# Rescheduling of the on-PE gather products, source one-hot builds and per-quad sums in the edge loop, with one PE tile fewer in the next-to-last block

A Trainium2 kernel in raw Bass, reviewed for correctness before it was run.

## The reference

~~~python
import numpy as np
import jax
import jax.numpy as jnp
def _softmax(x, axis=-1):
    return jax.nn.softmax(x, axis=axis)
def _gelu(x):
    return jax.nn.gelu(x, approximate=True)
def _silu(x):
    return jax.nn.silu(x)
def _sigmoid(x):
    return jax.nn.sigmoid(x)
def _layernorm(x, axis=-1, eps=1e-05):
    m = jnp.mean(x, axis=axis, keepdims=True)
    v = jnp.var(x, axis=axis, keepdims=True)
    return (x - m) / jnp.sqrt(v + eps)
def _scatter_add(tgt, idx, src, axis=0):
    return tgt.at[idx].add(src)
def _segment_sum(src, seg, n):
    return jax.ops.segment_sum(src, seg, n)
kernel_name = 'mk_gnn_resnorm_d1_gnn_r8_422397'
def setup_inputs(seed: int=0):
    np.random.seed(seed)
    _w = jnp.asarray
    def _rec_inputs():
        import jax
        import jax.numpy as jnp
        _gk = jax.random.key(seed)
        x = -6.415e-05 + 1 * jax.random.normal(jax.random.fold_in(_gk, 1), (1250, 512), jnp.float32)
        src = jax.random.randint(jax.random.fold_in(_gk, 2), (40000,), 0, 1250, jnp.int32)
        dst = jax.random.randint(jax.random.fold_in(_gk, 3), (40000,), 0, 1250, jnp.int32)
        _o = jnp.argsort(dst, stable=True)
        src = src[_o]
        dst = dst[_o]
        edge_weight1 = -0.00598325 + 0.997157 * jax.random.normal(jax.random.fold_in(_gk, 12), (40000, 1), jnp.float32)
        return (x, src, dst, edge_weight1)
    x, src, dst, edge_weight1 = _rec_inputs()
    def _L0_gnn_setup():
        import jax, jax.numpy as jnp
        import numpy as np
        N, D, E, L = (2500, 512, 20000, 4)
        BN_EPS = 1e-05
        def _gine_layer(x, src, dst, edge_attr, eps, We, be, W1, b1, gamma, beta, W2, b2):
            e = edge_attr @ We + be
            m = jax.nn.relu(x[src] + e)
            agg = jax.ops.segment_sum(m, dst, num_segments=x.shape[0])
            h = ((1.0 + eps) * x + agg) @ W1 + b1
            mu = jnp.mean(h, axis=0)
            var = jnp.mean(jnp.square(h - mu), axis=0)
            h = (h - mu) * jax.lax.rsqrt(var + BN_EPS) * gamma + beta
            h = jax.nn.relu(h)
            return jax.nn.relu(h @ W2 + b2)
        key = jax.random.key(seed)
        ks = jax.random.split(key, 10)
        x = jax.random.normal(ks[0], (N, D), dtype=jnp.float32)
        edge_index = jax.random.randint(ks[1], (2, E), 0, N, dtype=jnp.int64)
        edge_attr = jax.random.normal(ks[2], (E, 1), dtype=jnp.float32)
        s1 = 1.0 / np.sqrt(D)
        params = {'eps': jnp.zeros((L,), jnp.float32), 'We': jax.random.normal(ks[3], (L, 1, D), jnp.float32) * 1.0, 'be': jnp.zeros((L, D), jnp.float32), 'W1': jax.random.normal(ks[4], (L, D, D), jnp.float32) * s1, 'b1': jnp.zeros((L, D), jnp.float32), 'gamma': jnp.ones((L, D), jnp.float32), 'beta': jnp.zeros((L, D), jnp.float32), 'W2': jax.random.normal(ks[5], (L, D, D), jnp.float32) * s1, 'b2': jnp.zeros((L, D), jnp.float32)}
        return {'x': x, 'edge_index': edge_index, 'edge_attr': edge_attr, **params}
    _L0_gnn_all = _L0_gnn_setup()
    _L0_gnn_in = {k: v for k, v in _L0_gnn_all.items() if k in ('eps', 'We', 'be', 'W1', 'b1', 'gamma', 'beta', 'W2', 'b2')}
    del _L0_gnn_all
    return {'x': x, 'src': src, 'dst': dst, 'edge_weight1': edge_weight1, 'L0_gnn_eps': _L0_gnn_in['eps'], 'L0_gnn_We': _L0_gnn_in['We'], 'L0_gnn_be': _L0_gnn_in['be'], 'L0_gnn_W1': _L0_gnn_in['W1'], 'L0_gnn_b1': _L0_gnn_in['b1'], 'L0_gnn_gamma': _L0_gnn_in['gamma'], 'L0_gnn_beta': _L0_gnn_in['beta'], 'L0_gnn_W2': _L0_gnn_in['W2'], 'L0_gnn_b2': _L0_gnn_in['b2']}
def reference(x, src, dst, edge_weight1, L0_gnn_eps, L0_gnn_We, L0_gnn_be, L0_gnn_W1, L0_gnn_b1, L0_gnn_gamma, L0_gnn_beta, L0_gnn_W2, L0_gnn_b2):
    import jax
    import jax.numpy as jnp
    def _L0_gnn_ref(x, edge_index, edge_attr, eps, We, be, W1, b1, gamma, beta, W2, b2):
        import jax, jax.numpy as jnp
        import numpy as np
        N, D, E, L = (2500, 512, 20000, 4)
        BN_EPS = 1e-05
        def _gine_layer(x, src, dst, edge_attr, eps, We, be, W1, b1, gamma, beta, W2, b2):
            e = edge_attr @ We + be
            m = jax.nn.relu(x[src] + e)
            agg = jax.ops.segment_sum(m, dst, num_segments=x.shape[0])
            h = ((1.0 + eps) * x + agg) @ W1 + b1
            mu = jnp.mean(h, axis=0)
            var = jnp.mean(jnp.square(h - mu), axis=0)
            h = (h - mu) * jax.lax.rsqrt(var + BN_EPS) * gamma + beta
            h = jax.nn.relu(h)
            return jax.nn.relu(h @ W2 + b2)
        src, dst = (edge_index[0], edge_index[1])
        for l in range(L):
            x = _gine_layer(x, src, dst, edge_attr, eps[l], We[l], be[l], W1[l], b1[l], gamma[l], beta[l], W2[l], b2[l])
        return x
    edge_index = jnp.stack([src, dst])
    x = _layernorm(x + _L0_gnn_ref(x, edge_index, edge_weight1, L0_gnn_eps, L0_gnn_We, L0_gnn_be, L0_gnn_W1, L0_gnn_b1, L0_gnn_gamma, L0_gnn_beta, L0_gnn_W2, L0_gnn_b2), axis=-1)
    return x
_drawn_inputs = setup_inputs
def setup_inputs(seed=0):
    import zlib
    import numpy as np
    out = dict(_drawn_inputs(seed))
    spreads = {'L0_gnn_eps': (0.0, 2.0),
     'L0_gnn_be': (0.0, 0.1),
     'L0_gnn_b1': (0.0, 2.0),
     'L0_gnn_gamma': (1.0, 0.2),
     'L0_gnn_beta': (0.0, 0.1),
     'L0_gnn_b2': (0.0, 0.1)}
    factors = {}
    for name, (base, spread) in spreads.items():
        noise = np.random.default_rng([zlib.crc32(name.encode()), seed]).standard_normal(out[name].shape)
        drawn = base * np.exp(spread * noise) if base else spread * noise
        out[name] = jnp.asarray(drawn.astype(out[name].dtype))
    for name, factor in factors.items():
        out[name] = (out[name] * factor).astype(out[name].dtype)
    return out
~~~

## The kernel before

This version passed the check below.

Parts that the change does not touch are left out, as marked.

~~~python
import itertools
import numpy as np
import concourse.bass as bass
from concourse import mybir
from contextlib import ExitStack
def gnn_layers(nc, x_pad, src_t, src_late, dst_t, w_t, We, be, W1, W2, b2, vectors, eps, out):
    fp32 = mybir.dt.float32
    bf16 = mybir.dt.bfloat16
    fp32r = mybir.dt.float32r
    i32 = mybir.dt.int32
    u8 = mybir.dt.uint8
    ALU = mybir.AluOpType
    ACT = mybir.ActivationFunctionType
    P = 128
    L, D, _ = W1.shape
    C = D // P
    N = out.shape[0]
    BLOCKS = x_pad.shape[0] // P
    T_PAD = src_t.shape[1]
    EDGES = 32 * N
    WIN, RUN, MARGIN = 32, 4, 16
    PAIR = 16
    WINDOWS = PAIR // RUN
    STEP = 2 * PAIR
    HALF = P // 2
    T = -(-EDGES // P)
    LAST = T - (BLOCKS - 1) * STEP
    assert T_PAD == BLOCKS * STEP and STEP * P == P * EDGES // N
    QUADS = STEP // 4
    EPS = 1e-05
    TAIL = N - (BLOCKS - 1) * P + MARGIN
    WARM = 4
    GAP = 2
    GUARD = 2 * P
    PLACED = HALF + 2 * MARGIN
    table = nc.dram_tensor("node_table", (N + 1, D), fp32, kind="Internal").ap()
    def quads_of(pair, runs, tiles, sizes):
        window = [sum(j >= first for first in runs[1:]) for j in range(tiles)]
        turns = sorted(range(tiles), key=lambda j: (j - runs[window[j]], j))
        ends = np.cumsum(sizes)
        return [[(pair * PAIR + 4 * q + k, pair * PAIR + j, window[j]) for k, j in enumerate(turns[end - size:end])]
                for q, (size, end) in enumerate(zip(sizes, ends))]
    RUNS = list(range(0, PAIR, RUN))
    FULL = quads_of(0, RUNS, PAIR, [4] * 4) + quads_of(1, RUNS, PAIR, [4] * 4)
    PARTS = 2
    PRODUCTS = [(part, b) for part in range(PARTS) for b in range(BLOCKS)]
    SHORT = LAST - PAIR
    SHORT_RUNS = [-(-SHORT * g // WINDOWS) for g in range(WINDOWS)]
    FINAL = quads_of(0, RUNS, PAIR, [4] * 4) + quads_of(1, SHORT_RUNS, SHORT, [SHORT - 6, 3, 2, 1])
    W2_SLOT = STEP - 4
    FINAL[7] = [(W2_SLOT - 2 + k, tile, win) for k, (_, tile, win) in enumerate(FINAL[7])]
    assert all(slot < W2_SLOT for quad in FINAL for slot, _, _ in quad)
    assert len({slot for quad in FINAL for slot, _, _ in quad}) == LAST
    STEPS = [FULL] * (BLOCKS - 1) + [FINAL]
    BY_ROW = [1, 3, 5, 7, 8]
    ROW_TILE = STEP - 1
    AT_ONCE = 16
    ROW_BYTES = 4 * D
    ROW_GUARD, ROW_PIECE = 192, 32
    def pe_quads(l, i):
        if i == BLOCKS - 1:
            return (1, 4)
        if l == 0 and i < 4:
            return (3, 6 if i in BY_ROW else 7) if i else (4, 7)
        if i == 0:
            return (4, 7)
        if i == BLOCKS - 2:
            return (1, 3, 5, 6) if l else (1, 5)
        if i in BY_ROW:
            return (1, 3, 5, 6) if l or i > BLOCKS // 2 else (1, 3, 5)
        return (1, 3, 5, 7) if l else (1, 5, 7)
    ON_PE = [[{STEPS[i][q][-1][1] for q in pe_quads(l, i)} for i in range(BLOCKS)] for l in range(L)]
    PE_TILES = [[(i, q) for i in range(BLOCKS) for q in pe_quads(l, i)] for l in range(L)]
    BY_TILE = sorted((STEPS[i][q][-1][1], i % 2, i, q) for i, q in PE_TILES[-1])
    COLUMNS = {(i, q): k for k, (_, _, i, q) in enumerate(BY_TILE)}
    assert all(place in COLUMNS for tiles in PE_TILES for place in tiles)
    ORDER = [BLOCKS - 1] + list(range(BLOCKS - 1))
    ZERO_ROW = N
    EARLY = [(6, [13, 12]), (7, [11, 10, 3]), (8, [0, 1, 2]), (9, [4, 5, 6, 7])]
    WRITTEN = [written for written, _ in EARLY] + [BLOCKS]
    SLOT_TILE = {slot: (tile, q) for q, quad in enumerate(FULL) for slot, tile, _ in quad}
    EARLY_TILES = {SLOT_TILE[slot][0] for _, slots in EARLY for slot in slots}
    EARLY_COLUMNS, GROUP_COLUMNS = {}, []
    for _, slots in EARLY:
        first = len(COLUMNS) + len(EARLY_COLUMNS)
        for slot in sorted(slots):
            EARLY_COLUMNS[slot] = len(COLUMNS) + len(EARLY_COLUMNS)
        GROUP_COLUMNS.append((first, first + len(slots)))
    ALL_COLUMNS = len(COLUMNS) + len(EARLY_COLUMNS)
    MISSING = {slot: ORDER[written:] for written, slots in EARLY for slot in slots}
    ADD_ORDER = [3, 0, 1, 2, 4, 5, 6, 7, 10, 11, 12, 13]
    ONEHOT_AT = {3: (1, 0), 0: (1, 3), 1: (1, 5), 2: (1, 7), 4: (1, 9), 10: (0, 0), 11: (0, 3), 12: (0, 6),
                 5: (1, 0), 6: (1, 1), 7: (1, 2), 13: (1, 3)}
    AGAIN = [5, 6, 7, 13]
    ONEHOT_ORDER = [slot for slot in ADD_ORDER if slot not in AGAIN] + AGAIN
    EARLY_QUADS = {0: ADD_ORDER[:4], 1: ADD_ORDER[4:8], 2: ADD_ORDER[8:10], 3: ADD_ORDER[10:]}
    assert all(SLOT_TILE[slot][1] == q for q, slots in EARLY_QUADS.items() for slot in slots)
    assert not any(set(quads) & set(EARLY_QUADS) for quads in [pe_quads(L - 1, 0)])
    PE_DONE = [sum(len(tiles) for tiles in PE_TILES[:l]) for l in range(L + 1)]
    def shares_of(l):
        shares, done = {}, 0 if l else -1
        for k, (i, q) in enumerate(PE_TILES[l]):
            due = QUADS * i + q - 2
            places = range(done + 1, due + 1)
            cuts = [len(PRODUCTS) * m // len(places) for m in range(len(places) + 1)]
            for place, a, z in zip(places, cuts, cuts[1:]):
                shares[place] = (k, PRODUCTS[a:z])
                if k > 1:
                    bank_read = PE_TILES[l][k - 2]
                    assert place >= QUADS * bank_read[0] + bank_read[1]
            done = due
        return shares
    SHARES = [shares_of(l) for l in range(L)]
    FROM_X = (0, 1, 2, 3, QUADS - 1)
    ELSEWHERE = [[ON_PE[l][i] | (EARLY_TILES if l and i == 0 else set()) | ({ROW_TILE} if i in BY_ROW else set())
                  for i in range(BLOCKS)] for l in range(L)]
    LANDINGS = [[[16 * sum(tile not in ELSEWHERE[l][i] for _, tile, _ in quad) for quad in STEPS[i]]
                 for i in range(BLOCKS)] for l in range(L)]
    def tiles_of(quads, h):
        tiles = [t for q in quads[4 * h:4 * h + 4] for t in q]
        windows = [[t for t in tiles if t[2] == win] for win in range(WINDOWS)]
        return tiles, [w[0] for w in windows], [w[-1] for w in windows]
    ctx = ExitStack()
    with ctx:
        def sb(name, shape, dt=fp32):
            return ctx.enter_context(nc.sbuf_tensor(name, shape, dt))
        def sem(name):
            return ctx.enter_context(nc.semaphore(name))
        rows = sb("rows", [P, STEP, D])
        onehot = sb("onehot", [P, 2, PAIR, WIN])
        x_now = sb("x_now", [P, BLOCKS, D])
        table_parts = sb("table_parts", [P, PARTS, BLOCKS, D], fp32r)
        src_bc = sb("src_bc", [P, len(COLUMNS), P], mybir.dt.float16)
        src_cols = sb("src_cols", [P, ALL_COLUMNS])
        early_rest = sb("early_rest", [P, len(ADD_ORDER)])
# ... lines 136 to 156 left out
        EACH = len(EARLY_COLUMNS) // C
        def early_bc(a, z):
            assert a // EACH == (z - 1) // EACH
            guard = hT[:, a // EACH, 0:EACH * P // 2].bitcast(mybir.dt.float16)
            return guard.rearrange("q (b p) -> q b p", p=P)[:, a % EACH:a % EACH + z - a, :]
# ... lines 162 to 175 left out
        ident = sb("ident", [P, P])
        place = sb("place", [P, 3, P + PLACED])
        ones = early(0, C * P + T_PAD, P)
        node = sb("node", [P, BLOCKS])
# ... lines 180 to 208 left out
        def pb(name, shape):
            return ctx.enter_context(nc.psum_tensor(name, shape, fp32))
# ... lines 211 to 221 left out
        def place0(i, n=PLACED):
            return place[:, i % 3, 0:n]
        def place1(i, a, z):
            return place[:, i % 3, P + a:P + z]
        x_loaded = [sem(f"x_loaded{k}") for k in range(BLOCKS // 2)]
        dst_loaded = sem("dst_loaded")
# ... lines 228 to 254 left out
        src_onehot_ready = sem("src_onehot_ready")
        tile_gathered = sem("tile_gathered")
        hi_ready = sem("hi_ready")
        lo_ready = sem("lo_ready")
# ... lines 259 to 277 left out
        added_loaded = sem("added_loaded")
        landed = [sem(f"landed{q}") for q in range(QUADS)]
        v_ready = [sem(f"v_ready{q}") for q in range(QUADS)]
        quad_summed = [sem(f"quad_summed{q}") for q in range(QUADS)]
        onehot_ready = sem("onehot_ready")
        pair_copied = [sem(f"pair_copied{h}") for h in range(2)]
# ... lines 284 to 334 left out
        def rest_of_last(l):
            return y_ps[len(PE_TILES[l]) % 2][:, 0:D // 2].rearrange("p (c n) -> p c n", n=P)
        def sums_of(c, l, i):
            return rest_of_last(l)[:, c - C // 2, :] if i == BLOCKS - 1 and c >= C // 2 else uT_ps[:, c, :]
        def last_h(c):
            return [h_ps[:, 0, :], pair_ps[0][:, 0:P], pair_ps[1][:, 0:P], uT_ps[:, 0, :]][c]
        SLOW_SUMS = 8
# ... lines 342 to 346 left out
        WRITES = 16 * sum(len(real_rows(b)) for b in range(BLOCKS))
# ... lines 348 to 352 left out
        VECTORS, ADDED = 16 * 2, 16 * 2
# ... lines 354 to 357 left out
        SPREAD = [(k, min(k + C, len(COLUMNS))) for k in range(0, len(COLUMNS), C)]
        SPREAD += [(k, k + EACH) for k in range(len(COLUMNS), ALL_COLUMNS, EACH)]
        SPREADS = len(SPREAD)
        HALVES = [slice(0, D // 2), slice(D // 2, D)]
        def y_half(h):
            return y_ps[(BLOCKS - 1 + h) % 3][:, HALVES[h]]
        GROUPS = [slice(0, 1), slice(1, 2), slice(2, C)]
        LAG = 4
        AHEAD = 3
        HR_ORDER = [(m, c) for g in GROUPS for m in range(AHEAD) for c in range(C)[g]]
# ... lines 368 to 469 left out
        def _(pool):
# ... lines 471 to 478 left out
            nc.gpsimd.memset(hT[:, :, 0:GUARD], 0.0).then_inc(cleared, 1)
            def gather_quad(q, l, i, source, places):
                for slot, tile, _ in STEPS[i][q]:
                    if tile in ELSEWHERE[l][i]:
                        continue
                    t = STEP * i + tile
                    nc.gpsimd.indirect_dma_start(
                        rows[:, slot, :], None, source,
                        bass.IndirectOffsetOnAxis(places[:, t:t + 1], 0)).then_inc(landed[q], 16)
            pool.wait_ge(src_loaded, 16)
            pool.wait_ge(src_padded_ready, 1)
# ... lines 490 to 511 left out
            for k, b in enumerate(ORDER):
                staged_in[(STEP // 2 + b) // 4] = k + 1
            staged_in = {q: max(n for p, n in staged_in.items() if p <= q) for q in staged_in}
            with pool.If(slow == 0):
                for l in range(L):
# ... lines 517 to 519 left out
                    for i in range(BLOCKS):
                        for q in range(QUADS):
                            if l == 0 and i == 0 and q in FROM_X:
                                continue
# ... lines 524 to 540 left out
        def _(act):
# ... lines 542 to 580 left out
            def slow_scale_u(n, i):
                act.wait_ge(block_summed, n + 1)
                nc.scalar.copy(w_sum_cur[:, :], w_sum[:, bass.ds(i, 1)])
                nc.scalar.activation(u[:, :], x_now[:, bass.ds(i, 1), :].rearrange("p o d -> p (o d)"),
                                     ACT.Identity, scale=eps1[:, 0:1]).then_inc(u_scaled, 1)
            def copy_pair(h, n, summed, value):
                act.wait_ge(block_summed, n + 1)
                act.wait_ge(summed, value)
                nc.scalar.copy(pair_sb[:, h, :], pair_ps[h][:, :]).then_inc(pair_copied[h], 1)
            def finish_block(n):
# ... lines 591 to 652 left out
            def dense(l):
# ... lines 654 to 661 left out
                def bn_relus(m):
                    for k, (place, c) in enumerate(HR_ORDER):
                        if place == m or m == 0 and place < AHEAD:
                            if k == 0:
                                std_of(0)
                            for g, f in enumerate(GROUPS):
# ... lines 668 to 670 left out
                                if g + 1 < len(GROUPS) and k == AHEAD * f.start + (AHEAD - 1) * (f.stop - f.start):
                                    std_of(g + 1)
                            bn_relu(ORDER[place], c)
                def prepare_layer():
                    act.wait_ge(We_loaded, 16 * (l + 2))
# ... lines 676 to 720 left out
        def _(dve):
            done = [0]
            def then_wait(ins):
                done[0] += 1
                ins.then_inc(prep, 1)
                dve.wait_ge(prep, done[0])
            nc.vector.memset(ones[:, :], 1.0)
            nc.vector.memset(eps_col[:, :], EPS)
# ... lines 729 to 746 left out
            def window_begins(a, z, run):
                first = base_ps[:, a:z].rearrange("p (r k) -> p r k", k=run)[:, :, 0:1]
                return first.to_broadcast([P, (z - a) // run, run])
            def local_of(a, z, run):
                return nc.vector.tensor_tensor(
                    local_all[:, a:z].rearrange("p (r k) -> p r k", k=run),
                    row_all[:, a:z].rearrange("p (r k) -> p r k", k=run), window_begins(a, z, run), ALU.subtract)
            local_of(0, whole, RUN)
            for g, (a, z) in enumerate(zip(SHORT_RUNS, SHORT_RUNS[1:] + [T_PAD - whole])):
                last = local_of(whole + a, whole + z, z - a)
            then_wait(last)
            then_wait(nc.vector.scalar_tensor_tensor(rest[:, :], local_all[:, :], 0.0, rest[:, :], ALU.is_lt, ALU.add))
            nc.vector.scalar_tensor_tensor(rest[:, :], local_all[:, :], float(WIN - 1), rest[:, :],
                                           ALU.is_gt, ALU.add, accum_out=bad[:, :]).then_inc(bad_counted, 1)
            def make_onehot(to, at, tiles):
                return nc.vector.tensor_tensor(
                    to, cols_ps[:, 0:WIN].unsqueeze(1).to_broadcast([P, tiles, WIN]),
                    local_all[:, at:at + tiles].unsqueeze(2).to_broadcast([P, tiles, WIN]), ALU.is_equal)
            def make_src_onehot(l, k):
                at = COLUMNS[PE_TILES[l][k]]
                nc.vector.tensor_tensor(
                    src_onehot[:, k % 2, :, :], node_ps.unsqueeze(2).to_broadcast([P, BLOCKS, P]),
                    src_column(at).to_broadcast([P, BLOCKS, P]),
                    ALU.is_equal).then_inc(src_onehot_ready, 1)
            def early_bank(e):
                return [uT_ps[:, :, :].rearrange("p c n -> p (c n)"), h_ps[:, :, :].rearrange("p c n -> p (c n)"),
                        y_ps[0][:, :], y_ps[1][:, :]][e % 4]
            def make_early_onehot(slot):
                (buffer, at), blocks, k = ONEHOT_AT[slot], len(MISSING[slot]), EARLY_COLUMNS[slot]
                nc.vector.tensor_tensor(
                    src_onehot[:, buffer, at:at + blocks, :],
                    node[:, MISSING[slot][0]:MISSING[slot][-1] + 1].unsqueeze(2).to_broadcast([P, blocks, P]),
                    src_column(k).to_broadcast([P, blocks, P]), ALU.is_equal).then_inc(early_onehot_ready, 1)
            def add_early(l, e):
                slot = ADD_ORDER[e]
                dve.wait_ge(early_landed[slot], 16 * l)
                dve.wait_ge(early_gathered, len(ADD_ORDER) * (l - 1) + e + 1)
                nc.vector.tensor_tensor(rows[:, slot, :], early_bank(e), rows[:, slot, :],
                                        ALU.add).then_inc(early_added, 1)
            def make_early_src():
                first = len(COLUMNS)
                for g, (a, z) in enumerate(GROUP_COLUMNS):
                    low = P * ORDER[WRITTEN[g]] - MARGIN
                    last = nc.vector.tensor_scalar(early_rest[:, a - first:z - first], src_cols[:, a:z], float(low),
                                                   float(ZERO_ROW), ALU.is_ge, ALU.mult)
                last.then_inc(early_chain, 1)
                dve.wait_ge(early_chain, 1)
                nc.vector.scalar_tensor_tensor(early_rest[:, :], src_cols[:, first:], float(P * (BLOCKS - 1) - MARGIN),
                                               early_rest[:, :], ALU.is_lt, ALU.mult).then_inc(early_chain, 1)
                dve.wait_ge(early_chain, 2)
                nc.vector.tensor_tensor(early_src[:, :], src_cols[:, first:], early_rest[:, :],
                                        ALU.max).then_inc(early_src_ready, 1)
            def make_place(i):
                nc.vector.tensor_scalar(place0(i, P), cols_ps, target[:, 2 * i:2 * i + 1], None, ALU.is_equal)
                nc.vector.tensor_scalar(place1(i, 0, PLACED), cols_ps[:, 0:PLACED], target[:, 2 * i + 1:2 * i + 2], None,
                                        ALU.is_equal).then_inc(place_ready, 1)
            first = 0
            while first < len(BY_TILE):
                tile, _, i, q = BY_TILE[first]
                steps = 1
                while BY_TILE[first + steps:first + steps + 1] and BY_TILE[first + steps][0::2] == (tile, i + 2 * steps):
                    steps += 1
                k, t = COLUMNS[i, q], STEP * i + tile
                nc.vector.tensor_copy(src_cols[:, k:k + steps], src_all[:, t:t + 2 * STEP * (steps - 1) + 1:2 * STEP])
                first += steps
            for slot, k in EARLY_COLUMNS.items():
                tile = SLOT_TILE[slot][0]
# ... lines 814 to 825 left out
            for g, at in enumerate(windows):
                nc.vector.tensor_scalar(target[at, 0:2 * BLOCKS - 1], base_ps[at, RUNS[g]:whole:PAIR],
                                        place_in[at, 0:1], None, ALU.add)
                first = whole + SHORT_RUNS[g]
                last = nc.vector.tensor_scalar(target[at, 2 * BLOCKS - 1:2 * BLOCKS], base_ps[at, first:first + 1],
                                               place_in[at, 0:1], None, ALU.add)
            then_wait(last)
# ... lines 833 to 853 left out
            dve.wait_ge(row_numbers_loaded, 16 * len(BY_ROW))
            places = hT[0:len(BY_ROW), :, ROW_GUARD:ROW_GUARD + ROW_PIECE].bitcast(i32)
            nc.vector.tensor_scalar(places, places, float(ROW_BYTES), None, ALU.mult).then_inc(row_places_ready, 1)
            dve.wait_ge(staged, BLOCKS)
            dve.wait_ge(We_ready, 1)
# ... lines 859 to 866 left out
            def messages(q, l, i):
                dve.wait_ge(landed[q], landed_count(q, l, i))
                if l == 0 and i == 0 and q in FROM_X:
# ... lines 870 to 872 left out
                    last.then_inc(be_added, 1)
                    dve.wait_ge(be_added, FROM_X.index(q) + 1)
                for slot, tile, _ in STEPS[i][q]:
                    t = STEP * i + tile
                    We_of, row = We_ps[:, :], rows[:, slot, :]
                    if tile in ON_PE[l][i]:
                        k = PE_TILES[l].index((i, q))
                        dve.wait_ge(tile_gathered, PE_DONE[l] + k + 1)
                        We_of, row = We_bc[:, :], y_ps[k % 2][:, :]
                    if i in BY_ROW and tile == ROW_TILE:
                        m = BY_ROW.index(i)
                        dve.wait_ge(rows_landed[m % 2], rows_count(l, m))
                        row = row_buffers[m % 2][:, :]
                    last = nc.vector.scalar_tensor_tensor(rows[:, slot, :], We_of, negw_all[:, t:t + 1], row,
                                                          ALU.mult, ALU.max)
                last.then_inc(v_ready[q], 1)
            def finish_u(n, weight, ready):
# ... lines 890 to 922 left out
                last.then_inc(bn_ready, 1)
            def kept_stats(i):
                for c in range(C):
                    last = nc.vector.bn_stats(stats[:, c, i, :], hT[:, c, P * i:P * (i + 1)])
                return last
            def edge_step(l, i):
                n = BLOCKS * l + i
                for h in range(2):
                    dve.wait_ge(quad_summed[4 * h + 3], n + 1)
                    tiles = SHORT if i == BLOCKS - 1 and h == 1 else PAIR
                    make_onehot(onehot[:, h, 0:tiles, :], STEP * i + h * PAIR, tiles).then_inc(onehot_ready, 1)
                    for q in range(4 * h, 4 * h + 4):
                        if l and i == 0:
                            if q == 0:
                                add_early(l, 0)
                                for slot in AGAIN[:3]:
                                    make_early_onehot(slot)
                                add_early(l, 1)
                                add_early(l, 2)
                                make_early_onehot(AGAIN[3])
                                add_early(l, 3)
                            if q in EARLY_QUADS:
                                summed = sum(len(slots) for p, slots in EARLY_QUADS.items() if p <= q)
                                dve.wait_ge(early_added, len(ADD_ORDER) * (l - 1) + summed)
                        messages(q, l, i)
                        if l and i == 0 and q == 0:
                            for e in range(4, 8):
                                add_early(l, e)
                        if l and i == 0 and q == 1:
                            for e in range(8, 12):
                                add_early(l, e)
                            make_src_onehot(l, 0)
                            make_src_onehot(l, 1)
                        if l == 0 and i == 4 and q == 1:
                            make_early_src()
                        if i == 4 and q == 3:
                            negate_gamma(l)
                        if q in pe_quads(l, i):
                            k = PE_TILES[l].index((i, q)) + 2
                            if k < len(PE_TILES[l]):
                                make_src_onehot(l, k)
                        if q == 0 and l == 0 and i == 0:
                            w_onehots(0)
                            make_place(0)
                        if q == 1 and l == 0 and i == 0:
                            dve.wait_ge(src_bc_ready, SPREADS)
                            make_src_onehot(l, 0)
                        if q == 2 and l == 0 and i == 0:
                            make_src_onehot(l, 1)
                        if q == (3 if i < BLOCKS - 1 else 2) and l == 0:
                            keep_w(i).then_inc(w_sum_ready, 1)
                            dve.wait_ge(w_sum_ready, i + 1)
                        if i > 2 and q == (4 if i < BLOCKS - 1 else 7):
                            dve.wait_ge(h_copied, n)
                            kept_stats(i - 1)
                        if q == 5 and i < BLOCKS - 1 and l == 0:
                            w_onehots(i + 1)
                        if q == (6 if i < BLOCKS - 1 else 2):
                            finish_u(n, w_sum[:, i:i + 1], u_ready)
                        if q == 6 and i < BLOCKS - 1:
                            dve.wait_ge(block_summed, n + 1)
                            make_place(i + 1)
                        if q == 7 and i == BLOCKS - 1:
                            dve.wait_ge(h_copied, n + 1)
                            kept_stats(i)
# ... lines 988 to 1022 left out
            def slow_edges(l):
                sums = rows[:, SLOW_SUMS:SLOW_SUMS + BLOCKS, :]
                if l == 0:
                    dve.wait_ge(src_bc_ready, SPREADS)
                    make_src_onehot(l, 0)
                dve.wait_ge(lo_ready, BLOCKS * (l + 1))
                for q in FROM_X:
# ... lines 1030 to 1037 left out
                with dve.Fori(0, T) as t:
                    k0 = (2 + BLOCKS) * (T * l + t)
                    dve.wait_ge(slow_landed, 16 * (T * l + t + 1))
                    nc.vector.scalar_tensor_tensor(rows[:, 0, :], We_ps[:, :], negw_one[:, 0:1], rows[:, 0, :],
                                                   ALU.mult, ALU.max).then_inc(slow_chain, 1)
                    dve.wait_ge(slow_chain, k0 + 1)
                    nc.vector.scalar_tensor_tensor(rows[:, 1, :], We_ps[:, :], negw_one[:, 0:1], rows[:, 0, :],
# ... lines 1045 to 1071 left out
            def dense(l):
# ... lines 1073 to 1077 left out
                def add_b2_half(b, h):
                    summed, added = (half_summed, half_added) if h == 0 else (y_summed, y_added)
                    count = l + 1 if h == 0 else BLOCKS * (l + 1)
                    dve.wait_ge(summed, count)
                    nc.vector.tensor_tensor(y_stage(b)[:, HALVES[h]], y_half(h), b2_bc[:, HALVES[h]],
                                            ALU.add).then_inc(added, 1)
                    dve.wait_ge(added, count)
                if l == L - 1:
# ... lines 1086 to 1091 left out
                    for k, b in enumerate(ORDER):
# ... lines 1093 to 1098 left out
                        nc.vector.scalar_tensor_tensor(table_stage(b), y_stage(b), 0.0, x_now[:, b, :],
                                                       ALU.max, ALU.add).then_inc(ln_chain, 1)
                        dve.wait_ge(ln_chain, 2 * k + 1)
                        nc.vector.bn_stats(ln_stats[:, b, :], table_stage(b)).then_inc(ln_chain, 1)
# ... lines 1103 to 1107 left out
                else:
                    for k, b in enumerate(ORDER):
                        if k < BLOCKS - 1:
                            add_b2(k, b)
                            nc.vector.scalar_tensor_tensor(table_stage(b), y_stage(b), 0.0, be_bc[:, :],
                                                           ALU.max, ALU.add).then_inc(staged, 1)
                        else:
                            for h, f in enumerate(HALVES):
                                add_b2_half(b, h)
                                nc.vector.scalar_tensor_tensor(
                                    table_stage(b)[:, f], y_stage(b)[:, f], 0.0, be_bc[:, f],
                                    ALU.max, ALU.add).then_inc(staged if h else half_staged, 1)
                        if k:
                            lo_part(dve, nc.vector, k - 1, BLOCKS * (l + 1), lo_ready)
# ... lines 1122 to 1137 left out
        def _(pe):
# ... lines 1139 to 1167 left out
                        j = tile - h * PAIR
                        last = nc.tensor.matmul(w_ps[WIN * win:WIN * (win + 1), 3 * h:3 * h + 3],
                                                onehot_bf(h)[:, j, :], w_parts_cur[:, tile, :],
                                                start=t in firsts, stop=t in lasts)
                    last.then_inc(w_summed[h], 1)
            def place_w(b):
                pe.wait_ge(w_copied, 2 * b + 2)
                pe.wait_ge(place_ready, b + 1)
                nc.tensor.matmul(w_sum_ps, place0(b, P), pair_w[:, 0, :], start=True, stop=False, skip_group_check=True)
                if b:
                    nc.tensor.matmul(w_sum_ps[0:PLACED - HALF, :], place1(b - 1, HALF, PLACED), pair_w[:, 2, :],
                                     start=False, stop=False, skip_group_check=True)
                nc.tensor.matmul(w_sum_ps[HALF:P, :], place1(b, 0, HALF), pair_w[:, 1, :],
                                 start=False, stop=True, skip_group_check=True).then_inc(w_placed, 1)
            def sum_quad(q, l, i):
                h, quad = q // 4, STEPS[i][q]
                _, firsts, lasts = tiles_of(STEPS[i], h)
                pe.wait_ge(v_ready[q], BLOCKS * l + i + 1)
                for t in quad:
                    slot, tile, win = t
                    last = nc.tensor.matmul(pair_ps[h][WIN * win:WIN * (win + 1), :],
                                            onehot[:, h, tile - h * PAIR, :], rows[:, slot, :],
                                            start=t in firsts, stop=t in lasts)
                last.then_inc(quad_summed[q], 1)
            def sums_behind(q, l, i):
                apart = l and i == 0 and q < 4 or i == BLOCKS - 1 and q >= 4
                return [q] if apart else [q - 1, q] if q % 2 else []
            def edge_step(l, i):
                n = BLOCKS * l + i
                final = i == BLOCKS - 1
                for q in range(QUADS):
                    if q % 4 == 0:
                        pe.wait_ge(pair_copied[q // 4], n + 1)
                        pe.wait_ge(onehot_ready, 2 * n + q // 4 + 1)
                    for summed in sums_behind(q, l, i):
                        sum_quad(summed, l, i)
                    if l and i == 0 and q < 2:
                        make_early_rows(l, 8 + 2 * q)
                        make_early_rows(l, 9 + 2 * q)
                    if 0 < i:
                        if q == 0:
                            open_block(n - 1, l, i - 1, True)
                            add_first_pair(n - 1, l, i - 1)
                        if q == (1 if final else 2):
                            close_block(n - 1, i - 1)
                        if q == (2 if final else 3):
                            product_h(n - 1, l, i - 1)
                    gather_share(l, QUADS * i + q)
                    if q == 0 and l == 0 and i == 0:
                        sum_w(0)
                    if q == 1 and l == 0:
                        place_w(i)
                    if q == 3 and final:
                        open_block(n, l, i, True)
                    if q == 4 and final:
                        add_first_pair(n, l, i)
                    if q == 6 and not final and l == 0:
                        sum_w(i + 1)
            def gather_share(l, place):
                k, products = SHARES[l].get(place, (0, []))
                if not products:
                    return
                if products[0] == PRODUCTS[0]:
                    pe.wait_ge(src_onehot_ready, PE_DONE[l] + k + 1)
                    if k == 0:
                        pe.wait_ge(lo_ready, BLOCKS * (l + 1))
# ... lines 1234 to 1236 left out
                if products[-1] == PRODUCTS[-1]:
                    last.then_inc(tile_gathered, 1)
            def early_bank(e):
                return [uT_ps[:, :, :].rearrange("p c n -> p (c n)"), h_ps[:, :, :].rearrange("p c n -> p (c n)"),
                        y_ps[0][:, :], y_ps[1][:, :]][e % 4]
            def make_early_rows(l, e):
                slot = ADD_ORDER[e]
                buffer, at = ONEHOT_AT[slot]
                pe.wait_ge(early_onehot_ready, len(ADD_ORDER) * (l - 1) + ONEHOT_ORDER.index(slot) + 1)
                if e == 2:
                    pe.wait_ge(half_added, l)
# ... lines 1248 to 1252 left out
                for m, b, part in products:
                    if e == 0 and part == 0:
                        pe.wait_ge(lo_ready, BLOCKS * l + ORDER.index(b) + 1)
                    last = nc.tensor.matmul(early_bank(e), src_onehot[:, buffer, at + m, :], table_parts[:, part, b, :],
                                            start=(m, part) == (0, 0), stop=(m, b, part) == products[-1])
                last.then_inc(early_gathered, 1)
            def open_block(n, l, i, pairs):
# ... lines 1260 to 1262 left out
                for c, f in enumerate(chunks):
                    to = sums_of(c, l, i) if pairs else uT_ps[:, c, :]
                    last = nc.tensor.matmul(to, u[:, f], ident[:, :],
                                            start=(c == 0 or pairs and i == BLOCKS - 1 and c == C // 2),
                                            stop=not pairs, is_transpose=True, skip_group_check=True)
                if not pairs:
# ... lines 1269 to 1296 left out
            def product_last(n, l, i):
# ... lines 1298 to 1300 left out
                pe.wait_ge(w_sum_ready, min(i + 2, BLOCKS))
                for c, first, end in ((0, 0, 2), (1, 0, 2), (0, 2, C), (1, 2, C), (2, 0, C), (3, 0, C)):
                    if (c, first) == (0, 2):
                        pe.wait_ge(uT_copied, n + 2)
                    for k in range(first, end):
                        last = nc.tensor.matmul(last_h(c), W1_sb[:, k, c * P:(c + 1) * P], uT[:, k, :],
                                                start=(k == 0), stop=(k == C - 1), skip_group_check=True)
# ... lines 1308 to 1325 left out
            def edges(l):
# ... lines 1327 to 1332 left out
                for i in range(BLOCKS):
                    edge_step(l, i)
                idle_products(y_ps[1 - len(PE_TILES[l]) % 2][:, :], GAP)
                close_last(BLOCKS * l + i, l, i)
                product_last(BLOCKS * l + i, l, i)
# ... lines 1338 to 1379 left out
def kernel(**inputs):
    import concourse.bacc as bacc
    from concourse.bass_utils import run_bass_kernel_spmd
    P, STEP, MARGIN = 128, 32, 16
    x = np.asarray(inputs["x"])
    N, D = x.shape
# ... lines 1386 to 1396 left out
    L = W1.shape[0]
# ... lines 1398 to 1412 left out
    args = [nc.dram_tensor(name, a.shape, mybir.dt.from_np(a.dtype), kind="ExternalInput").ap()
            for name, a in arrays.items()]
    out = nc.dram_tensor("out", (N, D), mybir.dt.float32, kind="ExternalOutput").ap()
# ... lines 1416 to 1419 left out
~~~

## The change

The change aims to have each PE-gathered tile ready well before the Vector engine needs it. `shares_of` now finishes a tile's products about five quads ahead of use where possible, starting only after the tile two before it in the same bank has been consumed. The Vector engine builds the next source one-hot before a quad's messages rather than after them, and the PE sums every quad in its own place instead of in twos. One tile of block `BLOCKS - 2` returns to the DMA gather in layers 1 to 3, so the earlier schedule fits.

~~~diff
--- before.py
+++ after.py
@@ -64,9 +64,9 @@
             return (3, 6 if i in BY_ROW else 7) if i else (4, 7)
         if i == 0:
             return (4, 7)
         if i == BLOCKS - 2:
-            return (1, 3, 5, 6) if l else (1, 5)
+            return (1, 3, 5) if l else (1, 5)
         if i in BY_ROW:
             return (1, 3, 5, 6) if l or i > BLOCKS // 2 else (1, 3, 5)
         return (1, 3, 5, 7) if l else (1, 5, 7)
     ON_PE = [[{STEPS[i][q][-1][1] for q in pe_quads(l, i)} for i in range(BLOCKS)] for l in range(L)]
@@ -99,17 +99,18 @@
     PE_DONE = [sum(len(tiles) for tiles in PE_TILES[:l]) for l in range(L + 1)]
     def shares_of(l):
         shares, done = {}, 0 if l else -1
         for k, (i, q) in enumerate(PE_TILES[l]):
-            due = QUADS * i + q - 2
-            places = range(done + 1, due + 1)
+            used = QUADS * i + q
+            first = done + 1
+            if k > 1:
+                first = max(first, QUADS * PE_TILES[l][k - 2][0] + PE_TILES[l][k - 2][1])
+            done = max(first + 1, used - 5)
+            assert done <= used - 2
+            places = range(first, done + 1)
             cuts = [len(PRODUCTS) * m // len(places) for m in range(len(places) + 1)]
             for place, a, z in zip(places, cuts, cuts[1:]):
                 shares[place] = (k, PRODUCTS[a:z])
-                if k > 1:
-                    bank_read = PE_TILES[l][k - 2]
-                    assert place >= QUADS * bank_read[0] + bank_read[1]
-            done = due
         return shares
     SHARES = [shares_of(l) for l in range(L)]
     FROM_X = (0, 1, 2, 3, QUADS - 1)
     ELSEWHERE = [[ON_PE[l][i] | (EARLY_TILES if l and i == 0 else set()) | ({ROW_TILE} if i in BY_ROW else set())
@@ -767,8 +768,13 @@
                 nc.vector.tensor_tensor(
                     src_onehot[:, k % 2, :, :], node_ps.unsqueeze(2).to_broadcast([P, BLOCKS, P]),
                     src_column(at).to_broadcast([P, BLOCKS, P]),
                     ALU.is_equal).then_inc(src_onehot_ready, 1)
+            def next_src_onehot(l, i, q):
+                k = PE_TILES[l].index((i, q))
+                if k + 2 < len(PE_TILES[l]):
+                    dve.wait_ge(tile_gathered, PE_DONE[l] + k + 1)
+                    make_src_onehot(l, k + 2)
             def early_bank(e):
                 return [uT_ps[:, :, :].rearrange("p c n -> p (c n)"), h_ps[:, :, :].rearrange("p c n -> p (c n)"),
                         y_ps[0][:, :], y_ps[1][:, :]][e % 4]
             def make_early_onehot(slot):
@@ -943,8 +949,10 @@
                                 add_early(l, 3)
                             if q in EARLY_QUADS:
                                 summed = sum(len(slots) for p, slots in EARLY_QUADS.items() if p <= q)
                                 dve.wait_ge(early_added, len(ADD_ORDER) * (l - 1) + summed)
+                        if i and q in pe_quads(l, i):
+                            next_src_onehot(l, i, q)
                         messages(q, l, i)
                         if l and i == 0 and q == 0:
                             for e in range(4, 8):
                                 add_early(l, e)
@@ -956,12 +964,10 @@
                         if l == 0 and i == 4 and q == 1:
                             make_early_src()
                         if i == 4 and q == 3:
                             negate_gamma(l)
-                        if q in pe_quads(l, i):
-                            k = PE_TILES[l].index((i, q)) + 2
-                            if k < len(PE_TILES[l]):
-                                make_src_onehot(l, k)
+                        if i == 0 and q in pe_quads(l, i):
+                            next_src_onehot(l, i, q)
                         if q == 0 and l == 0 and i == 0:
                             w_onehots(0)
                             make_place(0)
                         if q == 1 and l == 0 and i == 0:
@@ -1188,20 +1194,16 @@
                     last = nc.tensor.matmul(pair_ps[h][WIN * win:WIN * (win + 1), :],
                                             onehot[:, h, tile - h * PAIR, :], rows[:, slot, :],
                                             start=t in firsts, stop=t in lasts)
                 last.then_inc(quad_summed[q], 1)
-            def sums_behind(q, l, i):
-                apart = l and i == 0 and q < 4 or i == BLOCKS - 1 and q >= 4
-                return [q] if apart else [q - 1, q] if q % 2 else []
             def edge_step(l, i):
                 n = BLOCKS * l + i
                 final = i == BLOCKS - 1
                 for q in range(QUADS):
                     if q % 4 == 0:
                         pe.wait_ge(pair_copied[q // 4], n + 1)
                         pe.wait_ge(onehot_ready, 2 * n + q // 4 + 1)
-                    for summed in sums_behind(q, l, i):
-                        sum_quad(summed, l, i)
+                    sum_quad(q, l, i)
                     if l and i == 0 and q < 2:
                         make_early_rows(l, 8 + 2 * q)
                         make_early_rows(l, 9 + 2 * q)
                     if 0 < i:
~~~

## The check

The check is the build for the chip, then a run in the instruction-level simulator with its race detector on. The run must end, and the outputs must be finite and agree with the reference within bounds. The ways it can end:

A. it passes
B. a data race: two accesses to the same memory (SBUF, PSUM or DRAM) that nothing orders, a PSUM bank conflict among them
C. a semaphore race: a wait that different increments can meet, or an increment or clear that is not ordered with a wait and can change what the wait sees
D. deadlock or hang: instructions wait on each other for ever, whether the build finds the cycle, the simulator stops, or the run times out
E. NaN or inf turns up in an output or on the way
F. wrong values: finite, but they differ from the reference by more than the check allows
G. a read of memory that was never written or still holds another tile's data, or an access out of bounds
H. the build refuses the kernel: no space, an operand or instruction that the hardware rules do not allow, or a check of the builder such as low-precision accumulation
I. the chip stops the program with an error

## The review, before the run

Numbers used: BLOCKS = 10, QUADS = 8, L = 4, T = 313, LAST = 25, SHORT = 9. A place is 8·i + q.

**PSUM banks `y_ps[k % 2]` (highest risk).** Gather k overwrites what `messages` read for tile k−2. The old order came from the one-hot being built after `messages`; for i > 0 that is gone. The new order has two parts. `first` is at least the use place of k−2, and `sum_quad(q, l, i)` now runs at every place ahead of `gather_share`. It does `pe.wait_ge(v_ready[q], BLOCKS * l + i + 1)`. The PE tile is the last of its quad, so that increment comes from the instruction that reads the bank. Closed.

For k = 0 and 1 in later layers, `make_src_onehot(l, 0)` and `(l, 1)` still follow `add_early` 8 to 11, which drain `y_ps`.

**`src_onehot[:, k % 2]`.** The build for k+2 waits `tile_gathered >= PE_DONE[l] + k + 1`, so the last product of gather k has finished reading. Builds stay in order k = 0, 1, 2…, one increment each. The PE wait of `PE_DONE[l] + k + 1` still matches.

**The assert `done <= used - 2`.**
- Layer 0 places run 0–1, 2–3, 4–6, 7–9, 11–14, 15–18, 19–22, 23–25, 27–28, 30–32, 33–34 and 37–38. The tight one is (7,6): used 62, places 59–60, limit 60.
- Layers 1–3 start 1–2 (limit 2), 3–4, 5–6, 7–8, 9–10, 11–12 (limit 12).
- Every (odd block, 6) tile lands exactly on its limit: 28 of 28, 44 of 44, 60 of 60.
- Block 8 gives 61–62, 63–64, 65–66; block 9 gives 67–68 and 69–71.

No place is shared by two tiles, and each range has at least two places.

**Deadlock.** Each gather ends at least two places before the `sum_quad` that needs it. For i > 0 the one-hot for k precedes the messages of tile k−2, which the PE has already waited for. In block 0 it follows those messages with no PE-dependent wait between except the one on `tile_gathered`, which those messages have already passed.

Even quads are now summed one place sooner. Vector waits before those messages point back: `keep_w` needs `place_w` at place 1, `kept_stats` needs `product_h` at place 3 of the block before, `make_place` needs the close at place 2. In block 0 of layer 0 the PE waits for v_ready[0], then for the one-hot built after messages(1); neither needs a later PE place.

**Pair banks and `onehot`.** The waits on `pair_copied` and `onehot_ready` still precede quads 0 and 4. Window start and stop flags follow the same quad order.

**Tile count.** Layers 1–3 go from 36 to 35 tiles; layer 0 stays at 25. `rest_of_last` becomes `y_ps[1]`, the bank of tile (9,1), consumed before `open_block` at q = 3. `idle_products` takes `y_ps[0]`, consumed at q = 4. Layer 0 already ran with this parity.

**Columns.** COLUMNS is 35 and SPREAD still has 9 + 4 entries, the ninth with three columns; `min(k + C, len(COLUMNS))` allows for it. All layer 0 tiles are in COLUMNS. The run copies lose only the single (8,6) entry.

**DMA counts.** `ELSEWHERE` and `LANDINGS` derive from `ON_PE`, so (8,6) goes from 48 to 64 on both sides.

**Numerics.** One tile moves from split-part products to an exact row gather. No loss.

**Least trust.** `make_src_onehot` reads `node_ps`, whose bank is not shown. Earlier gather completion lets that read overlap more PE work in layer 0. The Trainium skill's PSUM page says that two engines on one bank and quadrant collide even at different columns. However, the old code already left this read unordered with `place_w(4)`: the one-hot at (4,1) had no wait against it. It was likewise unordered with `sum_w(3)` at (2,6). The old version passed, so a shared bank is unlikely. The hidden spread code with a three-column group is the second doubt.

A 85%, B 5%, C 1%, D 4%, E 0.5%, F 1.5%, G 1%, H 1.5%, I 0.5%.
Forecast: A.

## The result

The version passed the check. It also gave the right result on a Trainium2 chip.

## An earlier try

An earlier version of this change failed with a data race:

~~~text
PsumBankConflict: PSUM bank conflict (core 0): PE WRITE(y_ps1) and the earlier DVE READ(y_ps1) both use PSUM bank 6, partitions 0-31, and nothing orders them: the earlier instruction is DVE instruction #294 and engine PE is only synchronized with DVE instructions through #290. Two engines may not access one 2048-byte PSUM bank within the same 32-partition quadrant at the same time, reads included and whether or not their bytes overlap (here partitions 0-127 on DVE and 0-127 on PE): the bank is one single-ported RAM per partition and the hardware does not arbitrate. On trn2 the NEFF runs to completion and NRT reports TRAINIUM_NC_ERROR_TYPE_PSUM_COLLISION (NRT_EXEC_COMPLETED_WITH_ERR, code 1004), a colliding read can return corrupted data and a colliding Activation or DVE write is mostly dropped; measured for every pairing of a PE write, an Activation read or write and a DVE read or write in one block, clean across quadrants and across banks. Order the two with a semaphore wait, or put them on different banks. (neuron-cc's scheduler fences such pairs, in a pass concourse does not run; Tile serializes the accesses to each PSUM bank.)
[cut]
~~~

From that version to this one:

~~~diff
--- before.py
+++ after.py
@@ -59,19 +59,19 @@
     ROW_GUARD, ROW_PIECE = 192, 32
     def pe_quads(l, i):
         if i == BLOCKS - 1:
             return (1, 4)
         if l == 0 and i < 4:
             return (3, 6 if i in BY_ROW else 7) if i else (4, 7)
         if i == 0:
             return (4, 7)
         if i == BLOCKS - 2:
-            return (1, 3, 5, 6) if l else (1, 5)
+            return (1, 3, 5) if l else (1, 5)
         if i in BY_ROW:
             return (1, 3, 5, 6) if l or i > BLOCKS // 2 else (1, 3, 5)
         return (1, 3, 5, 7) if l else (1, 5, 7)
     ON_PE = [[{STEPS[i][q][-1][1] for q in pe_quads(l, i)} for i in range(BLOCKS)] for l in range(L)]
     PE_TILES = [[(i, q) for i in range(BLOCKS) for q in pe_quads(l, i)] for l in range(L)]
     BY_TILE = sorted((STEPS[i][q][-1][1], i % 2, i, q) for i, q in PE_TILES[-1])
     COLUMNS = {(i, q): k for k, (_, _, i, q) in enumerate(BY_TILE)}
     assert all(place in COLUMNS for tiles in PE_TILES for place in tiles)
     ORDER = [BLOCKS - 1] + list(range(BLOCKS - 1))
@@ -1189,30 +1189,26 @@
                 h, quad = q // 4, STEPS[i][q]
                 _, firsts, lasts = tiles_of(STEPS[i], h)
                 pe.wait_ge(v_ready[q], BLOCKS * l + i + 1)
                 for t in quad:
                     slot, tile, win = t
                     last = nc.tensor.matmul(pair_ps[h][WIN * win:WIN * (win + 1), :],
                                             onehot[:, h, tile - h * PAIR, :], rows[:, slot, :],
                                             start=t in firsts, stop=t in lasts)
                 last.then_inc(quad_summed[q], 1)
-            def sums_behind(q, l, i):
-                apart = l and i == 0 and q < 4 or i == BLOCKS - 1 and q >= 4
-                return [q] if apart else [q - 1, q] if q % 2 else []
             def edge_step(l, i):
                 n = BLOCKS * l + i
                 final = i == BLOCKS - 1
                 for q in range(QUADS):
                     if q % 4 == 0:
                         pe.wait_ge(pair_copied[q // 4], n + 1)
                         pe.wait_ge(onehot_ready, 2 * n + q // 4 + 1)
-                    for summed in sums_behind(q, l, i):
-                        sum_quad(summed, l, i)
+                    sum_quad(q, l, i)
                     if l and i == 0 and q < 2:
                         make_early_rows(l, 8 + 2 * q)
                         make_early_rows(l, 9 + 2 * q)
                     if 0 < i:
                         if q == 0:
                             open_block(n - 1, l, i - 1, True)
                             add_first_pair(n - 1, l, i - 1)
                         if q == (1 if final else 2):
                             close_block(n - 1, i - 1)
~~~

## Which parts matter

Each of these was run through the same check:

- the change without its part at lines 68 to 68 (from `return (1, 3, 5, 6) if l else (1, 5)`) of the kernel before: passed the check
- the change without its part at lines 103 to 104 (from `due = QUADS * i + q - 2`) of the kernel before: deadlocked ("DeadlockException: Deadlock detected! / simulate(): machine quiescent with 15 timeline(s) still parked — deadlock: /   core 0 I-12052: parked on SemWait { wait: SyncWait { sync_type: semaphore, id: 202, ant_name: Some("quad_summed7"), wait_mode: sem_ge_imm, wait_value: Some(2), wait_reg: None }, receive_overhead_ns: 8 }")

## Why

**Bank `y_ps[k % 2]`.** Vector reads gather k in `messages`; the PE refills the same bank with gather k+2. The version before built the one-hot for k+2 after those messages, so `src_onehot_ready` ordered the refill. For `i > 0` the new code builds it ahead of `messages(q, l, i)`, and that order is gone.

Two lines together replace it. `first = max(first, QUADS * PE_TILES[l][k - 2][0] + PE_TILES[l][k - 2][1])` keeps the refill from starting before the place where tile k−2 is used. At that place `sum_quad(q, l, i)` stands ahead of `gather_share` and waits on `v_ready[q]`. The PE tile is last in its quad, so the increment comes from the instruction that reads the bank.

**What the earlier try shows.** It had the new schedule and the early one-hot, but still `return [q] if apart else [q - 1, q] if q % 2 else []`. At most even places the PE then summed nothing and did not wait on `v_ready`.

Count layer 0: the first ten tiles are (0,4), (0,7), (1,3), (1,6), (2,3), (2,7), (3,3), (3,6), (4,1), (4,5). Tile 8 ends at place 28, so tile 9 has `first` = max(29, 30) = 30, which is block 3, quad 6. Tile 7 is used there, and both sit in `y_ps[1]`, the bank the report names.

This is the only refill in layer 0 with `i > 0` that starts at its bank's use place on an even quad. In the later layers every refill that meets its bank again starts on an odd quad. Layer 0's tile 2 starts at place 4, but block 0 still builds its one-hot after the messages.

The numbers agree: the PE was synchronized through Vector instruction 290 and the read is 294. A one-hot followed by four messages gives that distance, if waits are not numbered.

The earlier try also had `(1, 3, 5, 6)` in block 8. The run that puts back only that line passed, so the unpaired `sum_quad` is the repair. The dropped tile is not needed for correctness.

**`src_onehot[:, k % 2]`.** `dve.wait_ge(tile_gathered, PE_DONE[l] + k + 1)` makes Vector wait for the last product of gather k before it overwrites that buffer. With the build now ahead of `messages`, which holds the same wait, leaving this line out would remove the order (not run).

**Progress.** `assert done <= used - 2` ends each gather before the place whose `sum_quad` needs it. Tight cases such as (7,6), places 59–60, meet it exactly.

**The deadlocked run.** Read literally, putting back lines 103 to 104 removes the new `done = max(first + 1, used - 5)`, while `done = due` stays deleted. Then `done` never moves, and every tile's range begins at the first place. The last tile of layer 0 (index 24, `due` 74) overwrites all 75 places, and its first product falls at place 3.

In code order the PE reaches `gather_share(0, 3)` before block 0's `sum_quad(7)`, and waits for 25 one-hots. Vector builds two in quads 1 and 2, then reaches `messages(4, 0, 0)` and waits for `tile_gathered` 1 before it can build a third. So the PE waits for Vector and Vector for the PE. Block 0's quad 7 is never summed, which fits a wait on `quad_summed7` for 2 if one increment is given at the start.

**Not settled.** The report does not name the engine parked on `quad_summed7`; on this reading it is not Vector, so the wait, or the call that makes it (such as one of `copy_pair`), lies in code left out. That run tests a half-restored function. The whole old `shares_of` with the other parts is not run. No run shows a gain in time.

## On a chip

This version gave the right result on a Trainium2 chip, so little is left open here. In general one right result would not by itself prove the bank order: the Trainium skill's page "PSUM — Partial Sum Buffer" says colliding accesses are not arbitrated and that a read near the edge of the overlap can be wrong without the error. The order rests on the code's `first` bound and `v_ready` wait; the race detector found nothing left unordered.

## The review in hindsight

The forecast was right, and it was decided at the right place. The step was: "The old order came from the one-hot being built after `messages`; for i > 0 that is gone." The review then found the replacement in two parts, `first` and the `sum_quad` wait at every place, and noted that the PE tile is last in its quad, so `v_ready` covers the read. That is the order the earlier try lacked.

Its list of layer 0 places includes 30–32, the one range whose bank order depends on unpaired sums, although it did not single it out. It also treated the dropped tile as harmless, and the check passed both with the tile dropped and with it put back.

The place it trusted least, the bank of `node_ps`, did not break. The review had itself argued that the version before left that read equally unordered and still passed. There is no real flaw in the reasoning.

## What to carry to other kernels

When a producer's work is moved ahead of a consumer's read, list what its old position ordered besides its own data; here a one-hot semaphore had also been guarding a PSUM bank. Then find the wait that takes over and check that it is executed ahead of the refill at every place where the refill can start: a wait that most even quads skipped left one even start open. A loop that carries a running bound such as `done` must be edited as a whole, since the run with one part put back deadlocked.
